# A change to a kernel

A Trainium2 kernel in raw Bass. Each change is traced through the code before it is run; then its result is given, and at the end why.

## The inputs

The reference program's inputs, by name, type and shape:

~~~text
L0_attn_hidden_states: float32 [1, 1024, 256]
L0_attn_Wq: float32 [256, 256]
L0_attn_Wk: float32 [256, 64]
L0_attn_Wv: float32 [256, 64]
L0_attn_Wo: float32 [256, 256]
L0_ffn_gate_w: float32 [60, 256]
L0_ffn_shared_gate_w: float32 [1, 256]
L0_ffn_w13: float32 [60, 352, 256]
L0_ffn_w2: float32 [60, 256, 176]
L0_ffn_se_gate_up_w: float32 [1408, 256]
L0_ffn_se_down_w: float32 [256, 704]
L0_c: float32 [1, 256]
L0_wmod: float32 [256, 1536]
~~~

## The kernel

This version passes the check below. Parts that the changes do not touch are left out, as marked.

~~~python
import concourse.bass as bass
from concourse import mybir
from contextlib import ExitStack
FULL = 30
def blocks_of(full, experts):
    halves = (experts - full) // 2
    pairs = (full + halves) // 2
    blocks, one, two = [], 0, full
    for q in range(pairs):
        blocks.append([one])
        one += 1
        if (q + 1) * halves // pairs > q * halves // pairs:
            blocks.append([two, two + 1])
            two += 2
        else:
            blocks.append([one])
            one += 1
    return blocks + [[r] for r in range(one, full)]
def adaln_layer(nc, x_in, cos_in, sin_in, c_in, wmod_in, wqkv_in, wo_in, wr_in, segu_in, sedn_in,
                w_in, plan_in, h2rows, ychoice, out):
    f32, bf16, i32, u32 = mybir.dt.float32, mybir.dt.bfloat16, mybir.dt.int32, mybir.dt.uint32
    ALU, ACT, AX = mybir.AluOpType, mybir.ActivationFunctionType, mybir.AxisListType
    S, D = x_in.shape
    P = 128
    NT, NC = S // P, D // P
    HD, NH, NG = 16, 16, 4
    HP = 32
    AR = 4 * HD
    BM = 2 * HD
    BR = BM + 2
# ... lines 31 to 44 stand in the diff
    SLAST = ISH - (NSC - 1) * P
    MAXOV = 33
    HOLDS = blocks_of(FULL, NE)
    SPARE = len(HOLDS)
    NBLK = SPARE + 1
    LOADS = [r for held in HOLDS for r in held]
    BLOCK_OF = [b for b, held in enumerate(HOLDS) for r in held]
    EPS = 1e-5
    RING = 10
    BUFS = RING
    XBUFS, FIRST = 2 * RING, RING
# ... lines 56 to 70 left out
    EARLY = NT - 3
    WARM = 16
    AT_BANK, WO_BANK, H2_BANK, LG_BANK, LAST_BANK = (5, 7, 5, 4), (5, 7, 5, 4), (4, 5, 5, 4), (7, 6), 4
    NB = SPARE + MAXOV
    LATE = SPARE % BUFS
    LATE_X = SPARE % XBUFS
    NBP = -(-NB // BUFS) * BUFS
# ... lines 78 to 80 left out
    with ctx:
        def sb(name, shape, dt=f32):
            return ctx.enter_context(nc.sbuf_tensor(name, shape, dt))
        def ps(name, shape):
            return ctx.enter_context(nc.psum_tensor(name, shape, f32))
        def sem(name):
            return ctx.enter_context(nc.semaphore(name))
        x = sb("x", [P, NT, D])
        xh = sb("xh", [P, NT, D])
# ... lines 90 to 93 left out
        QSB = sb("QSB", [P, NT, NH, AR], bf16)
# ... lines 95 to 102 left out
        OT = sb("OT", [P, 512])
        MOD = sb("MOD", [P, 2, D])
        modc = sb("modc", [P, 6, NC])
        wide = sb("wide", [P, NC * 6 * D])
        wqkv = sb("wqkv", [P, NC, QKV])
        wo = sb("wo", [P, NC, D])
        wr = sb("wr", [P, NC, NE + 1])
        segu = sb("segu", [P, NC, 2 * ISH])
        sedn = sb("sedn", [P, NSC, D])
        w = sb("w", [P, RING, WL])
# ... lines 113 to 121 left out
        stats = sb("stats", [P, NT, 6])
# ... lines 123 to 132 left out
        zero = sb("zero", [P, 4], u32)
        tab = sb("tab", [P, 2, NB], u32)
        top = sb("top", [P, NT, 8])
        top_slot = sb("top_slot", [P, NT, 8])
        weight = sb("weight", [P, NT, TOPK])
        sgate = sb("sgate", [P, 2, NT])
        row = sb("row", [P, NT * TOPK], bf16)
        blk = sb("blk", [P, NT * TOPK], bf16)
# ... lines 141 to 148 stand in the diff
        QTf = QT[:, :, :].rearrange("p h s -> p (h s)").bitcast(f32)
        rt = [v[:, 0:16 * (NH + NG) * 4].rearrange("p (k t n) -> p k t n", k=4, t=4)
              for v in (QTf, hT[:, :, :].rearrange("p c s -> p (c s)"))]
        small = wqkv[:, :, :].rearrange("p c n -> p (c n)")
        grid = NT * NE
        probs = SC[:, 0:grid].rearrange("p (t e) -> p t e", t=NT)
        slot = SC[:, grid:2 * grid].rearrange("p (t e) -> p t e", t=NT)
        mask = SC[:, :].bitcast(bf16)[:, 4 * grid:5 * grid].rearrange("p (t e) -> p t e", t=NT)
        gtmp = small[:, 0:2 * D].rearrange("p (k n) -> p k n", k=2)
        AT = qkv[:, :, :].rearrange("p t n -> p (t n)")[:, 0:NT * D].rearrange("p (t n) -> p t n", t=NT)
# ... lines 159 to 175 left out
        XG = carve(P, D, RING) + [qkvf[:, D * b:D * b + D] for b in range(XBUFS - RING)]
        XGT = carve(P, D, 2)
        YS = carve(P, D, 4) + [xhf[:, D * b:D * b + D] for b in range(BUFS - 4)]
        HS, HST = carve(P, 2 * I, 2), carve(P, 4 * P, 2)
        SL = [OT[:, I * b:I * b + I] for b in range(2)]
# ... lines 181 to 188 left out
        who = QTBb[0:NE, 704:705]
        ringf = w[:, :, :].rearrange("p r n -> p (r n)")
        shT_at = [wide[:, 3 * ISH:3 * ISH + NSC * P]] * (NT - 1) + [ringf[:, NT * TOPK * D:NT * TOPK * D + NSC * P]]
        shT_of = [v.rearrange("p (c n) -> p c n", c=NSC) for v in shT_at]
        YG2 = ringf[:, 0:NT * TOPK * D].rearrange("p (t k n) -> p t k n", t=NT, k=TOPK)
        YG = [ringf[:, TOPK * D * t:TOPK * D * (t + 1)].rearrange("p (k n) -> p k n", k=TOPK) for t in range(NT)]
        EP = [ps(f"EP{p}", [P, 2, 512]) for p in range(2)]
        M2 = ps("M2", [P, 2, 512])
# ... lines 197 to 208 stand in the diff
        s_ec, s_crep, s_mod, s_modev, s_modc, s_mod1 = (sem(n) for n in ("s_ec", "s_crep", "s_mod", "s_modev", "s_modc", "s_mod1"))
        s_var, s_h, s_tr, s_trev = (sem(n) for n in ("s_var", "s_h", "s_tr", "s_trev"))
        s_qkv, s_qkvev, s_rope, s_split, s_qs = (sem(n) for n in ("s_qkv", "s_qkvev", "s_rope", "s_split", "s_qs"))
        s_kb, s_qb, s_neg, s_negh, s_div, s_rsum, s_minus1 = (sem(n) for n in ("s_kb", "s_qb", "s_neg", "s_negh", "s_div", "s_rsum", "s_minus1"))
        s_qk, s_qkA, s_turn, s_k1, s_ropes = (sem(n) for n in ("s_qk", "s_qkA", "s_turn", "s_k1", "s_ropes"))
        s_k0 = sem("s_k0")
        m_fill, m_free, a_free, s_negm = sem("m_fill"), sem("m_free"), sem("a_free"), sem("s_negm")
        e_fill, e_done, pv_step = sem("e_fill"), sem("e_done"), sem("pv_step")
        s_at, s_atev, s_wog, s_ao, s_x1 = (sem(n) for n in ("s_at", "s_atev", "s_wog", "s_ao", "s_x1"))
        s_var2, s_h2, s_tr2, s_tr2ev = (sem(n) for n in ("s_var2", "s_h2", "s_tr2", "s_tr2ev"))
        s_lg, s_ld, s_pe, s_mask, s_weight = (sem(n) for n in ("s_lg", "s_ld", "s_pe", "s_mask", "s_weight"))
        s_gate, s_up, s_silu, s_shh, s_shtr, s_shT, s_dn, s_sh = (sem(n) for n in ("s_gate", "s_up", "s_silu", "s_shh", "s_shtr", "s_shT", "s_dn", "s_sh"))
        xg_ld, y_st = [sem(f"xg_ld{b}") for b in range(XBUFS)], [sem(f"y_st{b}") for b in range(BUFS)]
        m_xt, m_xtev, m_gu, m_silu, m_h, m_ht, m_htev, m_y, m_yev = (sem(f"m_{n}") for n in ("xt", "xtev", "gu", "silu", "h", "ht", "htev", "y", "yev"))
        o_ld = sem("o_ld")
        s_yg = [sem(f"s_yg{t}") for t in range(NT)]
        s_fin, out_st, dv, s_gated, s_weighted = sem("s_fin"), sem("out_st"), sem("dv"), sem("s_gated"), sem("s_weighted")
# ... lines 226 to 231 left out
        QK_COUNT, MOD_AT = (6, 6, 8, 8, 10, 12, 13, 15, 16, 16), (1, 1, 2, 3, 4, 4, 5, 6)
# ... lines 233 to 235 left out
        tt1 = slice(NT // 2, NT)
        q1 = qkv[:, tt1, 0:NH * HD].rearrange("p t (h d) -> p t h d", d=HD)
        HALVES = [slice(NT // 2 * h, NT // 2 * (h + 1)) for h in range(2)]
# ... lines 239 to 244 left out
        def rope_parts(tt, lo=0, hi=NH + NG):
            h, n = tt.start // 4, tt.stop - tt.start
            pr = qkv[:, tt, 0:(NH + NG) * HD].rearrange("p t (h i two) -> p t h i two", h=NH + NG, two=2)[:, :, lo:hi]
            cs = [w[:, tt, :].unsqueeze(2).to_broadcast([P, n, hi - lo, 4]) for w in (cosr, sinr)]
            R = [rt[h][:, k, tt.start - 4 * h:tt.stop - 4 * h].rearrange("p t (h i) -> p t h i", i=4)[:, :, lo:hi] for k in range(4)]
            return pr[:, :, :, 0:4, 0], pr[:, :, :, 0:4, 1], cs, R
        def qk_evac(item, bank):
            h, kind, part, j = item
            dst = QT if kind == "Q" else (KT, KTB)[part]
# ... lines 254 to 256 left out
        def _(sp):
            wm = wmod_in.rearrange("(c p) n -> p c n", p=P)
            for h in range(2):
                sp.dma_start(x[:, 4 * h:4 * h + 4, :],
                             x_in[512 * h:512 * h + 512, :].rearrange("(t p) d -> p t d", p=P)).then_inc(ld_x[h], 16)
                if h == 0:
                    sp.dma_start(ccol[:, 0, :], c_in).then_inc(ld_c, 16)
                    sp.dma_start(wmod[:, :, 0:2 * D], wm[:, :, 0:2 * D]).then_inc(ld_mod[0], 16)
            sp.dma_start(wqkv[:, :, :], wqkv_in.rearrange("(c p) n -> p c n", p=P)).then_inc(ld_qkv, 16)
            sp.dma_start(cosr[:, :, :], cos_in).then_inc(ld_rope, 16)
            sp.dma_start(sinr[:, :, :], sin_in).then_inc(ld_rope, 16)
            sp.dma_start(plan[0:NE, :], plan_in).then_inc(ld_plan, 16)
            sp.dma_start(wmod[:, :, 2 * D:6 * D], wm[:, :, 2 * D:6 * D]).then_inc(ld_mod[1], 16)
            sp.dma_start(wo[:, :, :], wo_in.rearrange("(c p) n -> p c n", p=P)).then_inc(ld_wo, 16)
            sp.dma_start(wr[:, :, :], wr_in.rearrange("(c p) n -> p c n", p=P)).then_inc(ld_wr, 16)
            sp.dma_start(segu[:, :, :], segu_in.rearrange("(c p) n -> p c n", p=P)).then_inc(ld_sh, 16)
            sp.dma_start(sedn[:, 0:NSC - 1, :],
                         sedn_in[0:(NSC - 1) * P, :].rearrange("(c p) n -> p c n", p=P)).then_inc(ld_sh, 16)
            sp.dma_start(sedn[P - SLAST:P, NSC - 1, :], sedn_in[(NSC - 1) * P:ISH, :]).then_inc(ld_sh, 16)
# ... lines 276 to 289 stand in the diff
            sp.wait_ge(s_over, 1)
            sp.wait_ge(m_y, BLOCK_OF[NE - RING] + 1)
            overflow_weights(0, ld_w[0])
            nov = sp.value_load(novi[0:1, 0:1], min_val=1, max_val=MAXOV)
            with sp.If(nov > 1):
                with sp.Fori(1, nov) as b:
                    sp.wait_ge(m_yev, b + (NBLK - 1))
                    overflow_weights(b, o_ld)
            for b in range(BUFS):
                if b != LATE:
                    sp.wait_ge(y_st[b], 16 * len(range(b, NBLK, BUFS)))
            sp.wait_ge(y_st[LATE], nov * 16 + 16 * (SPARE // BUFS))
            for t in range(NT):
                sp.dma_start(YG[t], ychoice[TOPK * P * t:TOPK * P * (t + 1), :].rearrange("(p k) n -> p k n", k=TOPK)).then_inc(s_yg[t], 16)
            for n, t in enumerate(LAST_OUT):
                sp.wait_ge(s_fin, n + 1)
                sp.dma_start(out[t * P:(t + 1) * P, :], x[:, t, :]).then_inc(out_st, 16)
            sp.wait_ge(out_st, 16 * NT)
        @block.gpsimd
        def _(pool):
# ... lines 310 to 337 left out
            def minus_max(u):
                g, qh = q_unit(u)
                part = QSB[:, 4 * qh:4 * qh + 4, 4 * g:4 * g + 4, :]
                pool.wait_ge(s_neg, u + 1)
                pool.tensor_copy(part[:, :, :, BM], negm[:, u % 2]).then_inc(s_negh, 1)
                pool.wait_ge(s_negh, u + 1)
                pool.tensor_tensor(part[:, :, :, BM + 1], negm[:, u % 2], part[:, :, :, BM], ALU.subtract).then_inc(s_negm, 1)
            def divide(u):
                g, qh = q_unit(u)
                o = OT[:, :].rearrange("p (t j c) -> p t j c", t=4, j=4)
# ... lines 348 to 361 left out
            def turn_half_1(lo, hi):
                a, b, cs, R = rope_parts(HALVES[1], lo, hi)
# ... lines 364 to 387 left out
            for h in range(2):
                tt = slice(4 * h, 4 * h + 4)
# ... lines 390 to 394 left out
            numbers = small[:, 4 * P:5 * P + 1].bitcast(i32)
# ... lines 396 to 403 left out
            pool.iota(numbers[:, 0:NBP].rearrange("p (a b) -> p a b", b=BUFS), pattern=[[0, NBP // BUFS], [P, BUFS]],
# ... lines 405 to 411 left out
            for h in range(2):
                tt = slice(4 * h, 4 * h + 4)
                pool.wait_ge(s_var2, h + 1)
                pool.tensor_tensor(rstd[:, tt], veps[:, tt], mhalf[:, 0:4], ALU.pow).then_inc(s_rstd, 1)
                if h == 0:
                    pool.wait_ge(ld_sh, 48)
                    pool.wait_ge(s_wog, 2)
                    pool.tensor_tensor(sedn[:, :, :], sedn[:, :, :], MOD[:, 1:2, :].to_broadcast([P, NSC, D]), ALU.mult).then_inc(s_gated, 1)
            pool.wait_ge(ld_plan, 16)
            pool.tensor_copy(planb, plan[0:NE, 0:3].unsqueeze(2).to_broadcast([NE, 3, P])).then_inc(s_plan, 1)
            def rows_of(e, b, done):
                pool.indirect_dma_start(out=XG[b], out_offset=None, in_=h2rows,
                                        in_offset=bass.IndirectOffsetOnAxis(ap=tab[:, 0, e:e + 1], axis=0),
                                        bounds_check=S - 1, oob_is_err=False).then_inc(done, 16)
            def send(e, b):
                pool.indirect_dma_start(out=ychoice, out_offset=bass.IndirectOffsetOnAxis(ap=tab[:, 1, e:e + 1], axis=0),
                                        in_=YS[b], in_offset=None, bounds_check=S * TOPK - 1, oob_is_err=False).then_inc(y_st[b], 16)
# ... lines 429 to 432 left out
            for e in range(NBLK):
                ahead = FIRST + e
                if ahead < NBLK:
# ... lines 436 to 438 left out
                pool.wait_ge(m_yev, e + 1)
                send(e, e % BUFS)
            pool.wait_ge(s_over, 1)
            nov = pool.value_load(novi[0:1, 0:1], min_val=1, max_val=MAXOV)
            with pool.If(nov > 1):
                with pool.Fori(1, nov) as i:
                    n = MAXOV - 1
                    late, spare = tab[:, :, SPARE:NB], small[:, 0:2 * n].bitcast(u32).rearrange("p (k b) -> p k b", k=2)
                    nil = zero[:, 0:1].unsqueeze(2).to_broadcast([P, 2, n])
                    pool.wait_ge(y_st[LATE], i * 16 + 16 * (SPARE // BUFS))
# ... lines 449 to 453 left out
                    rows_of(SPARE, LATE_X, xg_ld[LATE_X])
                    pool.wait_ge(m_yev, i + NBLK)
                    pool.tensor_tensor(zero[:, 2:3], zero[:, 0:1], zero[:, 0:1], ALU.add)
                    send(SPARE, LATE)
        @block.scalar
        def _(act):
# ... lines 460 to 485 left out
            def later_mod(b):
                act.wait_ge(s_mod, b + 2)
                if b == 0:
                    ins = nc.scalar.activation(MOD[:, :, :], BANK[6].rearrange("p (b n) -> p b n", b=2), ACT.Copy)
# ... lines 490 to 509 left out
            def take_output(u):
                act.wait_ge(m_fill, O_FILL[u])
                nc.scalar.activation(OT[:, :], MR[(O_FILL[u] - 1) % 3], ACT.Copy).then_inc(a_free, 1)
            def take_sums(u):
# ... lines 514 to 516 left out
                nc.scalar.activation(OT[:, :], PV, ACT.Copy).then_inc(s_atev, 1)
# ... lines 518 to 526 left out
            def router_exp(h):
                act.wait_ge(s_ld, h + 1)
                tt = slice(4 * h, 4 * h + 4)
# ... lines 530 to 573 left out
            for t in range(2, EARLY):
# ... lines 575 to 587 left out
            def silu(e, b, first=False):
                act.wait_ge(m_gu, e + 1)
                if not first:
                    act.wait_ge(m_h, e - 1)
                nc.scalar.activation(SL[b], BANK[b][:, 0:I], ACT.Silu).then_inc(m_silu, 1)
# ... lines 593 to 606 left out
            with act.If(nov > 1):
                with act.Fori(1, nov) as i:
                    rows_T(i + NBLK, 0)
                    act.wait_ge(m_gu, i + NBLK)
                    act.wait_ge(m_h, i + (NBLK - 1))
                    nc.scalar.activation(SL[0], BANK[0][:, 0:I], ACT.Silu).then_inc(m_silu, 1)
# ... lines 613 to 628 left out
        def _(dve):
# ... lines 630 to 634 left out
            def statistics(h, var_sem):
                for t in range(4 * h, 4 * h + 4):
                    ins = nc.vector.bn_stats(stats[:, t, :], x[:, t, :])
                then(ins)
                for t in range(4 * h, 4 * h + 4):
                    ins = nc.vector.bn_aggr(mv[:, t, :], stats[:, t, :])
                then(ins)
                nc.vector.tensor_scalar(veps[:, 4 * h:4 * h + 4], mv[:, 4 * h:4 * h + 4, 1], EPS, None, ALU.add).then_inc(var_sem, 1)
            def normalise(h, dst, done, each):
                for t in range(4 * h, 4 * h + 4):
                    ins = nc.vector.tensor_scalar(dst[:, t, 0:D], x[:, t, :], mv[:, t, 0:1], rstd[:, t:t + 1], ALU.subtract, ALU.mult)
                    if (t + 1) % each == 0:
                        ins.then_inc(done, 1)
# ... lines 648 to 667 left out
            for i in range(2):
                tt = slice(2 * i, 2 * i + 2)
# ... lines 670 to 737 left out
            for k in range(2):
                g0 = gtmp[:, 0, :]
                g1 = gtmp[:, 1, :]
                nc.vector.tensor_scalar(g0, MOD[:, k, :], 0.0, 2.0, ALU.is_ge, ALU.mult)
                then(nc.vector.scalar_tensor_tensor(out=g1, in0=MOD[:, k, :], scalar=-1.0, in1=MOD[:, k, :], op0=ALU.mult, op1=ALU.max))
                then(nc.vector.tensor_scalar(g1, g1, 0.25, None, ALU.max))
                ins = nc.vector.scalar_tensor_tensor(out=MOD[:, k, :], in0=g0, scalar=-1.0, in1=g1, op0=ALU.add, op1=ALU.mult)
# ... lines 745 to 747 left out
                else:
                    then(ins)
                    dve.wait_ge(ld_wo, 16)
                    nc.vector.tensor_tensor(wo[:, :, :], wo[:, :, :], MOD[:, 0:1, :].to_broadcast([P, NC, D]), ALU.mult).then_inc(s_wog, 1)
            dve.wait_ge(a_free, 2 * U - 1)
            nc.vector.reciprocal(rsum[:, U % 2], OT[:, :].rearrange("p (t j c) -> p t j c", t=4, j=4)[:, :, :, HD]).then_inc(s_rsum, 1)
            def second_norm(h):
                for tp in (2 * h, 2 * h + 1):
# ... lines 756 to 759 left out
                    for t in (2 * tp, 2 * tp + 1):
                        ins = nc.vector.bn_stats(stats[:, t, :], x[:, t, :])
                then(ins)
                for t in range(4 * h, 4 * h + 4):
                    ins = nc.vector.bn_aggr(mv[:, t, :], stats[:, t, :])
# ... lines 765 to 775 left out
            def shared_out(t):
                dve.wait_ge(s_dn, t + 1)
                ins = nc.vector.scalar_tensor_tensor(out=x[:, t, :], in0=BANK[6 + t % 2][:, 0:D], scalar=sgate[:, 0, t:t + 1],
                                                     in1=x[:, t, :], op0=ALU.mult, op1=ALU.add)
                ins.then_inc(s_sh, 1)
                dve.wait_ge(s_sh, t + 1)
# ... lines 782 to 784 left out
            def probabilities(h):
                tt = slice(4 * h, 4 * h + 4)
# ... lines 787 to 796 left out
            def choose(h):
                tt = slice(4 * h, 4 * h + 4)
# ... lines 799 to 825 left out
            dve.wait_ge(ld_plan, 16)
            then(nc.vector.tensor_scalar(reverse, iotaf[:, 0:NE], -1.0, float(NE - 1), ALU.mult, ALU.add))
            shared_mul(2)
            dve.wait_ge(s_count, 1)
# ... lines 830 to 832 left out
            nc.vector.tensor_scalar(ahead_of, key[0:NE, :], key_col, None, ALU.is_lt).then_inc(s_route, 1)
            dve.wait_ge(s_look, 1)
            nc.vector.tensor_scalar(perm, places[0:NE, :], plan[0:NE, 4:5], None, ALU.is_equal).then_inc(s_route, 1)
            dve.wait_ge(s_route, 2)
            then(nc.vector.tensor_tensor(picked, perm, iotaf[0:NE, 0:NE], ALU.mult))
            nc.vector.tensor_reduce(out=who, in_=picked, axis=AX.X, op=ALU.max).then_inc(s_route, 1)
            dve.wait_ge(s_look, 2)
            nc.vector.tensor_copy(order[:, :], BANK[6][0:1, 320:320 + NE]).then_inc(s_route, 1)
            nc.vector.tensor_tensor(over, cnt, shares, ALU.subtract)
            nc.vector.tensor_copy(limit, limits).then_inc(s_route, 1)
            dve.wait_ge(s_route, 5)
# ... lines 844 to 849 left out
            then(nc.vector.tensor_scalar(off, off, float(P), float(P * SPARE), ALU.mult, ALU.add))
# ... lines 851 to 853 left out
            nc.vector.tensor_tensor(slot[:, :, :], late, slots, ALU.add).then_inc(s_route, 1)
            dve.wait_ge(s_route, 6)
            def whole(dst, src, n, first=0, last=None):
                then(nc.vector.tensor_scalar(dst, src, 0.5 * (1 - n) - first, 1.0 / n, ALU.add, ALU.mult))
                then(nc.vector.tensor_scalar(dst, dst, float(3 * 2 ** 22), None, ALU.add))
                then(nc.vector.tensor_scalar(dst if last is None else last, dst, -float(3 * 2 ** 22), None, ALU.add))
            def choices():
                blk4, blkf4, row4 = (v[:, :].rearrange("p (t k) -> p t k", k=TOPK) for v in (blk, blkf, row))
                first = top_slot[:, :, 0:TOPK]
# ... lines 863 to 866 left out
                whole(blkf4, first, P, first=1, last=blk4)
                then(nc.vector.scalar_tensor_tensor(out=row4, in0=blk4, scalar=-float(P), in1=first, op0=ALU.mult, op1=ALU.add))
            def places_by_block(h):
                ch = slice(16 * h, 16 * h + 16)
                nc.vector.tensor_tensor(by_block[:, ch, :], iotab[:, 0:NB].unsqueeze(1).to_broadcast([P, 16, NB]),
                                        blk[:, ch].unsqueeze(2).to_broadcast([P, 16, NB]), ALU.is_equal).then_inc(s_eq, 1)
            def places_by_row(h):
                ch = slice(16 * h, 16 * h + 16)
                nc.vector.tensor_tensor(by_row[:, ch, :], iotab[:, 1:P + 1].unsqueeze(1).to_broadcast([P, 16, P]),
                                        row[:, ch].unsqueeze(2).to_broadcast([P, 16, P]), ALU.is_equal).then_inc(s_one, 1)
            def table():
                both = tabf[:, 0:2, :].rearrange("p k b -> p (k b)")
                hi, lo, none, k, token, tile = (tabf[:, n, :] for n in range(6))
# ... lines 880 to 882 left out
                nc.vector.tensor_scalar(none, lo, 0.0, None, ALU.is_equal)
# ... lines 884 to 886 left out
                then(nc.vector.scalar_tensor_tensor(out=token, in0=tile, scalar=float(P), in1=lo, op0=ALU.mult, op1=ALU.add))
                then(nc.vector.tensor_scalar(token, token, -1.0, None, ALU.add))
                nc.vector.tensor_tensor(lo, token, apart[:, 0:NB], ALU.add)
                then(nc.vector.scalar_tensor_tensor(out=hi, in0=token, scalar=float(TOPK), in1=apart[:, 0:NB], op0=ALU.mult, op1=ALU.add))
                nc.vector.tensor_copy(tab[:, 0, :], lo).then_inc(s_tab, 1)
# ... lines 892 to 910 left out
            ove = QSBf[0:1, 0:MAXOV * NE].rearrange("p (b e) -> p b e", b=MAXOV)
            whose = sm[0:1, 704:704 + MAXOV]
            then(nc.vector.tensor_tensor(ove, inc[0:1, :].unsqueeze(1).to_broadcast([1, MAXOV, NE]),
                                         iotaf[0:1, 0:MAXOV].unsqueeze(2).to_broadcast([1, MAXOV, NE]), ALU.is_le))
            then(nc.vector.reduce_sum(whose, ove, AX.X))
            nc.vector.tensor_scalar(ovei[0:1, 0:MAXOV], whose, float(NE - 1), None, ALU.min).then_inc(s_over, 1)
            def weights_of(t):
                b = t % 2
                then(nc.vector.tensor_tensor(PR[:, b], taken_slot[:, t, :].unsqueeze(1).to_broadcast([P, TOPK, NE]),
                                             top_slot[:, t, 0:TOPK].unsqueeze(2).to_broadcast([P, TOPK, NE]), ALU.is_equal))
                then(nc.vector.tensor_tensor(PR[:, b], PR[:, b], probs[:, t, :].unsqueeze(1).to_broadcast([P, TOPK, NE]), ALU.mult))
# ... lines 922 to 964 stand in the diff
            with dve.If(nov_r > 1):
# ... lines 966 to 972 stand in the diff
                for k in range(TOPK):
                    for t in tiles:
                        ins = nc.vector.scalar_tensor_tensor(out=x[:, t, :], in0=YG[t][:, k, :], scalar=weight[:, t, k:k + 1],
                                                             in1=x[:, t, :], op0=ALU.mult, op1=ALU.add)
                        if k == TOPK - 1 and t in ends:
                            ins.then_inc(s_fin, 1)
                    if k < TOPK - 1 or t not in ends:
                        then(ins)
            def add_up(t):
                both = slice(t, t + 2)
# ... lines 983 to 986 left out
            def last_shared_out(t, ends):
                dve.wait_ge(s_dn, t + 1)
                ins = nc.vector.scalar_tensor_tensor(out=x[:, t, :], in0=BANK[6 + t % 2][:, 0:D], scalar=sgate[:, 0, t:t + 1],
                                                     in1=x[:, t, :], op0=ALU.mult, op1=ALU.add)
                ins.then_inc(s_fin if ends else s_sh, 1)
# ... lines 992 to 1003 left out
        def _(pe):
            mm, tr = nc.tensor.matmul, nc.tensor.transpose
            I_ = ident[:, :]
            def transpose_tiles(src, bank, tp):
                for t in range(2):
                    for c in range(NC):
                        o = (t * NC + c) * P
                        ins = tr(bank[:, o:o + P], src[:, 2 * tp + t, c * P:(c + 1) * P], I_)
                return ins
            def mod_columns(k, bank, parts=((0, 0), (0, 1), (1, 0), (1, 1))):
                for m, d in parts:
                    for c in range(NC):
                        o = (k + m) * D + d * P
                        at = (2 * (k > 0) + m) * NC + d
                        ins = mm(bank[:, at:at + 1], wmod[:, c, o:o + P], ccol[:, 3, c:c + 1], start=c == 0, stop=c == NC - 1)
                return ins
            pe.wait_ge(s_const, 2)
            for n in range(WARM):
                mm(BANK[7].rearrange("p (a n) -> p a n", a=4), onesb[:, :], onesb[:, :].unsqueeze(1).to_broadcast([P, 4, P]), start=True, stop=True)
            pe.wait_ge(s_crep, 1)
            pe.wait_ge(ld_mod[0], 16)
            def keep_busy(n, bank=BANK[7]):
                for _ in range(n):
                    mm(bank[:, P:4 * P].rearrange("p (a n) -> p a n", a=3), onesb[:, :], onesb[:, :].unsqueeze(1).to_broadcast([P, 3, P]), start=True, stop=True)
# ... lines 1028 to 1043 left out
            def later_mod(i):
# ... lines 1045 to 1049 left out
                if i < 4:
                    b, c = divmod(i, NC)
                    k = (2, 5)[b]
                    ins = mm(BANK[6][:, b * D:(b + 1) * D], crep[:, c, :], wmod[:, c, k * D:(k + 1) * D], start=c == 0, stop=c == NC - 1)
# ... lines 1054 to 1057 left out
            def transpose_qk(item, bank, done):
                h, kind, part, j = item
# ... lines 1060 to 1062 left out
                else:
                    pe.wait_ge(*((s_kb, h + 1) if part else (s_k1, 3) if h else (s_split, 4)))
                for i in range(2):
                    for t in range(4):
# ... lines 1067 to 1069 left out
                        elif part == 0:
# ... lines 1071 to 1074 left out
                        for m, src in enumerate(parts):
                            ins = tr(b[n * m:n * m + n, o:o + P], src, identb[:, :])
                ins.then_inc(done, 1)
            def transpose_later(n):
                if n >= 5:
                    pe.wait_ge(s_qkA, n - 4)
                elif n == 4:
                    pe.wait_ge(s_k0, 1)
                transpose_qk(QK[n], BANK[n % 4], s_qk)
            for t in range(NT):
# ... lines 1085 to 1088 left out
                for c in range(NC):
                    ins = mm(BANK[(7 + t) % 8][:, 0:QKV], hT[:, c, t * P:(t + 1) * P], wqkv[:, c, :], start=c == 0, stop=c == NC - 1)
# ... lines 1091 to 1107 left out
            def scores_for_max(k, heads):
# ... lines 1109 to 1111 left out
                for j in heads:
                    rows = slice(AR * (j % 2), AR * (j % 2) + AR)
                    mm(fill(m_free), QT[rows, 2 * g + j // 2, q0:q0 + P], KT[rows, g, 512 * c:512 * c + 512], start=True, stop=True).then_inc(m_fill, 1)
            def transpose_B(u):
# ... lines 1116 to 1119 left out
                for j in range(2):
                    for t in range(4):
                        o = (4 * j + t) * P
                        h = 4 * g + 2 * j
                        ins = tr(b[0:AR + BR, o:o + P], QSB[:, 4 * qh + t, h:h + 2, :].rearrange("p h c -> p (h c)")[:, 0:AR + BR], identb[:, :])
                ins.then_inc(m_fill, 1)
            def transpose_output(u):
# ... lines 1127 to 1131 left out
                for t in range(4):
                    ins = tr(b[:, t * P:(t + 1) * P], OT[:, t * P:(t + 1) * P], I_)
                ins.then_inc(m_fill, 1)
            def scores(n, p):
# ... lines 1136 to 1139 left out
                keys, queries = slice(tt * P, (tt + 1) * P), slice(512 * qh, 512 * qh + 512)
                for i in range(2):
                    rows = slice(AR * i, AR * i + AR)
                    mm(EP[p][:, i, :], KT[rows, g, keys], QT[rows, 2 * g + p, queries], start=True, stop=False)
                for i in range(2):
                    rows = slice(AR * i, AR * i + BR)
                    ins = mm(EP[p][:, i, :], KTB[rows, g, keys], QTB[rows, u % 2, p, :], start=False, stop=True)
                ins.then_inc(e_fill, 1)
            def output(n):
# ... lines 1149 to 1153 left out
                for j in range(4):
                    ins = mm(PV[HP * j:HP * j + HP, :], VA[:, tt, g, :], PT[n % 3][:, j, :], start=tt == 0, stop=tt == NT - 1)
# ... lines 1156 to 1158 left out
            def project(tp, tiles=(0, 1)):
                pe.wait_ge(s_wog, 1)
                pe.wait_ge(s_trev, NT // 2 + tp + 1)
                for t in tiles:
                    for c in range(NC):
                        ins = mm(BANK[WO_BANK[tp]][:, t * D:(t + 1) * D], hT[:, c, (2 * tp + t) * P:(2 * tp + t + 1) * P],
# ... lines 1165 to 1170 left out
            for k in range(LEAD):
                if k == NT // 2:
                    pe.wait_ge(s_qkA, QK.index((1, "K", 0, 0)))
                first, last = (QK_COUNT[k - 1] if k else 2), QK_COUNT[k]
                scores_for_max(k, (2, 3))
                mods = [i for i, at in enumerate(MOD_AT) if at == k]
                for i in mods[:1]:
                    later_mod(i)
                for n in range(first, (first + last + 1) // 2):
                    transpose_later(n)
                scores_for_max(k, (0, 1))
                for n in range((first + last + 1) // 2, last):
# ... lines 1183 to 1237 left out
            def logits(tiles):
                for t in tiles:
                    pe.wait_ge(s_tr2ev, t // 2 + 1)
                    for c in range(NC):
                        ins = mm(BANK[LG_BANK[t // 4]][:, t * (NE + 1):(t + 1) * (NE + 1)], h2T[:, c, t * P:(t + 1) * P], wr[:, c, :],
                                 start=c == 0, stop=c == NC - 1)
                return ins
            def shared_half(t, part, a):
                for c in range(NC):
                    o = part * ISH + a * SHH
                    ins = mm(EP[part][:, a, 0:SHH], h2T[:, c, t * P:(t + 1) * P], segu[:, c, o:o + SHH], start=c == 0, stop=c == NC - 1)
                return ins
            def shared_in(t, part, done):
                if t:
                    pe.wait_ge(s_shh if part else s_silu, t)
                shared_half(t, part, 0)
                shared_half(t, part, 1).then_inc(done, 1)
# ... lines 1255 to 1276 left out
            def counts_and_ranks():
                pe.wait_ge(s_mask, 2)
                for t in range(NT):
                    mm(BANK[6][:, 0:NE], onesb[:, :], mask[:, t, :], start=t == 0, stop=t == NT - 1)
                for t in range(NT):
                    ins = mm(BANK[6][0:NE, 64:65], mask[:, t, :], onesb[:, 0:1], start=t == 0, stop=t == NT - 1)
                ins.then_inc(s_count, 1)
                mm(BANK[7][:, 0:NT * NE].rearrange("p (t e) -> p t e", t=NT), upper[:, :], mask, start=True, stop=False)
                for t in range(NT - 1):
                    n = NT - 1 - t
                    mm(BANK[7][:, (t + 1) * NE:NT * NE].rearrange("p (t e) -> p t e", t=n), onesb[:, :],
                       mask[:, t, :].unsqueeze(1).to_broadcast([P, n, NE]), start=False, stop=False)
            def places():
                pe.wait_ge(s_route, 1)
                mm(BANK[6][:, 128:128 + NE], onesb[0:NE, :], ahead_of, start=True, stop=True).then_inc(s_look, 1)
            def shares():
                pe.wait_ge(s_plan, 1)
                pe.wait_ge(s_route, 2)
                mm(BANK[7][:, 0:NT * NE].rearrange("p (t e) -> p t e", t=NT), planb[:, 0, :], perm.unsqueeze(1).to_broadcast([NE, NT, NE]),
                   start=False, stop=True)
                for k in (1, 2):
                    mm(BANK[6][:, 128 + 64 * k:128 + 64 * k + NE], planb[:, k, :], perm, start=True, stop=True)
                pe.wait_ge(s_route, 3)
                mm(BANK[6][0:1, 320:320 + NE], who, identb[0:NE, 0:NE], start=True, stop=True).then_inc(s_look, 1)
            def shared_T(t):
# ... lines 1302 to 1304 left out
                for c in range(NSC):
                    o = min(c * P, ISH - P)
                    ins = tr(BANK[4 + c // 4][:, (c % 4) * P:(c % 4 + 1) * P], shh[t % 2][:, o:o + P], I_)
                ins.then_inc(s_shtr, 1)
            def shared_chunks(t, chunks):
                for c in chunks:
                    ins = mm(BANK[6 + t % 2][:, 0:D], shT_of[t][:, c, :], sedn[:, c, :], start=c == 0, stop=c == NSC - 1)
                return ins
            def shared_down(t):
# ... lines 1314 to 1316 left out
                if t >= 2:
                    pe.wait_ge(s_sh, t - 1)
                else:
                    pe.wait_ge(s_route, 5 + t)
# ... lines 1321 to 1330 left out
            def cells(h):
# ... lines 1332 to 1337 left out
                for i in range(16 * h, 16 * h + 16):
                    ins = mm(BANK[5][:, 256:256 + 2 * NB], by_row[:, i, :], values[:, i].rearrange("p v b -> p (v b)"),
# ... lines 1340 to 1356 left out
            def rows(b, q, ld, n):
                pe.wait_ge(ld, n)
                for c in range(NC):
                    ins = tr(BANK[2 + b][:, c * P:(c + 1) * P], XG[q][:, c * P:(c + 1) * P], I_)
                ins.then_inc(m_xt, 1)
            def lanes_of(e):
                held = [k for k in range(NE) if BLOCK_OF[k] == e] if e < SPARE else [NE]
                n = P // len(held)
                return [(k % RING, k // RING + 1, n * i, n) for i, k in enumerate(held)]
            alone = [(0, 0, 0, P)]
            def gate_up(e1, b, lanes):
# ... lines 1368 to 1374 stand in the diff
                                 start=c == 0, stop=c == NC - 1)
# ... lines 1376 to 1404 stand in the diff
                rows(e % 2, r, xg_ld[r], 16 * (e // XBUFS + 1))
            def transposed(e):
                if e >= 2:
                    pe.wait_ge(m_xtev, e - 1)
                rows_of(e)
            def blocks_down(q, split):
                blocks = [lanes_of(2 * q), lanes_of(2 * q + 1)]
                return [halves_of(lanes) for lanes in blocks] if split else blocks
            def has_shared(q):
                return len(lanes_of(2 * q + 1)) > 1
            transposed(0)
            transposed(1)
            shared_down(EARLY - 1)
            for q in range(NBLK // 2):
                e, b = 2 * q, q % 2
                if q:
                    pe.wait_ge(m_h, e - 1)
                gate_up(e + 1, 0, lanes_of(e))
                if q:
                    hidden_T(e, 1 - b)
                if e + 2 < NBLK:
# ... lines 1426 to 1455 stand in the diff
            shared_in(6, 0, s_gate)
            shared_T(5)
            shared_in(6, 1, s_up)
            pe.wait_ge(m_yev, NBLK)
            shared_down(5)
            shared_in(7, 0, s_gate)
            shared_T(6)
            shared_in(7, 1, s_up)
# ... lines 1464 to 1468 left out
def kernel(**inputs):
    import numpy as np
    import concourse.bacc as bacc
    from concourse.bass_utils import run_bass_kernel_spmd
    a = {k[3:]: np.asarray(v) for k, v in inputs.items()}
    S, D = a["attn_hidden_states"].shape[1:]
    P, NC = 128, D // 128
    E, I2, _ = a["ffn_w13"].shape
    I = I2 // 2
    half = 8
    inv = (np.float32(1.0) / np.float32(10000.0) ** (np.arange(0, half, 2, dtype=np.float32) / np.float32(half))).astype(np.float32)
    ang = np.arange(S, dtype=np.float32)[:, None] * inv[None, :]
    table = lambda f: np.ascontiguousarray(f(ang).astype(np.float32).reshape(S // P, P, half // 2).transpose(1, 0, 2))
    arrays = {
        "x": a["attn_hidden_states"][0],
        "cos": table(np.cos), "sin": table(np.sin),
        "c": a["c"][0].reshape(NC, P).T,
        "wmod": a["wmod"],
        "wqkv": np.concatenate([a["attn_Wq"], a["attn_Wk"], a["attn_Wv"]], axis=1),
        "wo": a["attn_Wo"],
        "wr": np.concatenate([a["ffn_gate_w"], a["ffn_shared_gate_w"]], axis=0).T,
# ... lines 1490 to 1502 stand in the diff
        for i, r in enumerate(held):
            share = P // len(held)
            plan[r, 0:3] = P * b + share * i, P * b + share * i + share, share
    plan[:, 3], plan[:, 4] = np.arange(E)[::-1], np.arange(E)
    arrays["plan"] = plan
    arrays = {k: np.ascontiguousarray(v) for k, v in arrays.items()}
    nc = bacc.Bacc("TRN2", target_bir_lowering=False, num_devices=1)
    f32 = mybir.dt.float32
    args = [nc.dram_tensor("in_" + k, v.shape, f32, kind="ExternalInput").ap() for k, v in arrays.items()]
    tables = [nc.dram_tensor(k, shape, f32, kind="Internal").ap() for k, shape in
              (("h2rows", (S, D)), ("ychoice", (S * 4, D)))]
    o = nc.dram_tensor("out", (S, D), f32, kind="ExternalOutput").ap()
    adaln_layer(nc, *args, *tables, o)
    r = run_bass_kernel_spmd(nc, [{"in_" + k: v for k, v in arrays.items()}], core_ids=[0])
    return np.asarray(r.results[0]["out"]).reshape(1, S, D)
~~~

## The check

Each version is built for the chip and then run in the instruction-level simulator with its race detector on. The run must end, and the outputs must be finite and agree with the reference within bounds. A version can fail by a data race, a semaphore race, a deadlock, NaN or inf, wrong values, a read of memory that it has not written, or a refusal by the build. The simulator fills memory that was never written with NaN and refuses most reads of bytes that still belong to an earlier tile.

## Change 1, to the kernel above

~~~diff
--- before.py
+++ after.py
@@ -31,14 +31,11 @@
     NP = NH // 2
     QKV = (NH + 2 * NG) * HD
     NE, TOPK = 60, 4
-    I = (w_in.shape[2] - D - D // 2) // (2 * NC)
+    I = (w_in.shape[2] - 2 * D) // (2 * NC)
     I13 = 2 * I
-    OWN = 112
-    REST = I - OWN
-    OWN_AT = (0, I + REST)
-    HALF = P // 2
-    W_OWN, W_REST = NC * I13, NC * I13 + D
-    WL = W_REST + D // 2
+    HK = I // 2
+    W_2 = NC * I13
+    WL = W_2 + 2 * D
     ISH = segu_in.shape[1] // 2
     SHH = ISH // 2
     NSC = (ISH + P - 1) // P
@@ -141,8 +138,8 @@
         blkf = sb("blkf", [P, NT * TOPK])
         iotab = sb("iotab", [P, P + 1], bf16)
         novi = sb("novi", [1, 1], i32)
-        ovei = sb("ovei", [1, MAXOV + 1], i32)
-        order = sb("order", [1, NE], i32)
+        ovei = stats[:, :, :].rearrange("p t n -> p (t n)").bitcast(i32)[0:1, 0:MAXOV + 1]
+        order = OT[:, :].bitcast(i32)[0:1, 2 * I:2 * I + NE]
         KSA = SC[:, :].bitcast(bf16)[:, 0:NT * NG * 3 * HD].rearrange("p (t g c) -> p t g c", t=NT, g=NG)
         KSB = QS[:, NT * NH * AR:NT * NH * AR + NT * NG * AR].rearrange("p (t g c) -> p t g c", t=NT, g=NG)
         crep = OT[:, 0:NC * P].rearrange("p (c n) -> p c n", c=NC)
@@ -197,12 +194,12 @@
         PM = ps("PM", [P, 2, 512])
         BANK = [EP[0][:, 0], EP[0][:, 1], EP[1][:, 0], EP[1][:, 1], M2[:, 0], M2[:, 1], PM[:, 0], PM[:, 1]]
         PV = BANK[6]
-        YP = [PM[:, :, P * i:P * i + P] for i in range(2)]
+        Y = [BANK[6], BANK[7]]
         MR = [BANK[4], BANK[5], BANK[7]]
         ld_x, ld_c, ld_rope, ld_mod = [sem("ld_x0"), sem("ld_x1")], sem("ld_c"), sem("ld_rope"), [sem("ld_mod0"), sem("ld_mod1")]
         ld_qkv, ld_wo, ld_wr, ld_sh = sem("ld_qkv"), sem("ld_wo"), sem("ld_wr"), sem("ld_sh")
         ld_w = [sem(f"ld_w{r}") for r in range(RING)]
-        ld_plan, s_plan, s_count, s_look, s_route, m_rest = (sem(n) for n in ("ld_plan", "s_plan", "s_count", "s_look", "s_route", "m_rest"))
+        ld_plan, s_plan, s_count, s_look, s_route = (sem(n) for n in ("ld_plan", "s_plan", "s_count", "s_look", "s_route"))
         s_eq, s_one, s_lo, s_hi, s_cells, s_read, s_tab = (sem(n) for n in ("s_eq", "s_one", "s_lo", "s_hi", "s_cells", "s_read", "s_tab"))
         h2_st, s_zero, m_next, s_over = sem("h2_st"), sem("s_zero"), sem("m_next"), sem("s_over")
         s_ident, s_const, s_iota, s_pad, s_rstd, s_va = (sem(n) for n in ("s_ident", "s_const", "s_iota", "s_pad", "s_rstd", "s_va"))
@@ -276,14 +273,17 @@
             for h in range(2):
                 sp.wait_ge(s_h2, h + 1)
                 sp.dma_start(h2rows[512 * h:512 * h + 512, :].rearrange("(t p) d -> p t d", p=P), AT[:, 4 * h:4 * h + 4, :]).then_inc(h2_st, 16)
+            def weights(x, r, done):
+                sp.dma_start(w[:, r, 0:W_2], w_in[bass.ds(x, 1), :, 0:W_2].rearrange("e p n -> p (e n)")).then_inc(done, 16)
+                sp.dma_start(w[0:HK, r, W_2:WL], w_in[bass.ds(x, 1), 0:HK, W_2:WL].rearrange("e p n -> p (e n)")).then_inc(done, 16)
             def load(k):
                 x = sp.value_load(order[0:1, LOADS[k]:LOADS[k] + 1], min_val=0, max_val=NE - 1)
                 if k >= RING:
                     sp.wait_ge(m_y, BLOCK_OF[k - RING] + 1)
-                sp.dma_start(w[:, k % RING, :], w_in[bass.ds(x, 1), :, :].rearrange("e p n -> p (e n)")).then_inc(ld_w[k % RING], 16)
+                weights(x, k % RING, ld_w[k % RING])
             def overflow_weights(b, done):
                 x = sp.value_load(ovei[0:1, bass.ds(b, 1)], min_val=0, max_val=NE - 1)
-                sp.dma_start(w[:, 0, :], w_in[bass.ds(x, 1), :, :].rearrange("e p n -> p (e n)")).then_inc(done, 16)
+                weights(x, 0, done)
             sp.wait_ge(s_route, 4)
             for k in range(NE):
                 load(k)
@@ -922,43 +922,34 @@
                 nc.vector.reduce_sum(weight[:, t, :], PR[:, b], AX.X).then_inc(s_weight, 1)
             def hidden_T(p1, b, experts=2):
                 dve.wait_ge(m_ht, p1)
-                H = BANK[4 + b]
-                nc.vector.tensor_copy(HST[b][0:OWN, 0:experts * P], H[0:OWN, 0:experts * P]).then_inc(m_htev, 1)
                 for i in range(experts):
-                    here, there = slice(REST * i, REST * i + REST), slice(REST * (1 - i), REST * (1 - i) + REST)
-                    nc.vector.tensor_copy(HST[b][there, 3 * P:4 * P], H[here, 2 * P:3 * P])
-                nc.vector.tensor_copy(HST[b][0:experts * REST, 2 * P:3 * P], H[0:experts * REST, 2 * P:3 * P]).then_inc(m_rest, 1)
+                    nc.vector.tensor_copy(HST[b][0:HK, 2 * P * i:2 * P * (i + 1)], BANK[4 + b][0:HK, 2 * P * i:2 * P * (i + 1)]).then_inc(m_htev, 1)
             def hidden(e1, b, pb):
                 dve.wait_ge(m_silu, e1)
-                if b == 0:
-                    nc.vector.tensor_tensor(HS[pb][:, 0:I], SL[b], BANK[b][:, I:2 * I], ALU.mult).then_inc(m_h, 1)
-                else:
-                    nc.vector.tensor_tensor(HS[pb][:, I:I + REST], SL[b][:, OWN:I], BANK[b][:, I + OWN:2 * I], ALU.mult)
-                    nc.vector.tensor_tensor(HS[pb][:, I + REST:2 * I], SL[b][:, 0:OWN], BANK[b][:, I:I + OWN], ALU.mult).then_inc(m_h, 1)
-            def result(e, k, sent, i, until):
+                nc.vector.tensor_tensor(HS[pb][:, I * b:I * b + I], SL[b], BANK[b][:, I:2 * I], ALU.mult).then_inc(m_h, 1)
+            def result(k, sent, y, until):
                 dve.wait_ge(m_y, until)
                 if sent is not None:
                     dve.wait_ge(y_st[k % BUFS], sent)
-                nc.vector.tensor_tensor(YS[k % BUFS].rearrange("p (d n) -> p d n", d=NC), YP[i],
-                                        MOD[:, 1, :].rearrange("p (d n) -> p d n", d=NC), ALU.mult).then_inc(m_yev, 1)
+                nc.vector.tensor_tensor(YS[k % BUFS], y, MOD[:, 1, :], ALU.mult).then_inc(m_yev, 1)
             def results(q):
                 for i in range(2):
                     e = 2 * q + i
-                    result(e, e, 16 * (e // BUFS) if e >= BUFS else None, i, 2 * q + 2)
+                    result(e, 16 * (e // BUFS) if e >= BUFS else None, Y[q % 2][:, D * i:D * i + D], e + 1)
             shared_out(EARLY - 1)
             for q in range(NBLK // 2):
                 e, b = 2 * q, q % 2
-                if q >= 2:
-                    results(q - 2)
                 if q >= 1:
                     hidden_T(q, 1 - b)
                 hidden(e + 1, 0, b)
+                if q >= 2:
+                    results(q - 2)
                 hidden(e + 2, 1, b)
                 if 2 <= q < NT + 2:
                     weights_of(q - 2)
             last = (NBLK // 2) % 2
+            hidden_T(NBLK // 2, 1 - last)
             results(NBLK // 2 - 2)
-            hidden_T(NBLK // 2, 1 - last)
             results(NBLK // 2 - 1)
             dve.wait_ge(s_over, 1)
             nov_r = dve.value_load(novi[0:1, 0:1], min_val=1, max_val=MAXOV)
@@ -966,7 +957,7 @@
                 with dve.Fori(1, nov_r) as i:
                     hidden(i + NBLK, 0, last)
                     hidden_T(i + NBLK // 2, last, experts=1)
-                    result(i + (NBLK - 1), LATE, i * 16 + 16 * (SPARE // BUFS), 0, i + NBLK)
+                    result(LATE, i * 16 + 16 * (SPARE // BUFS), Y[last][:, 0:D], i + NBLK)
             def combine(tiles, ends):
                 for t in tiles:
                     dve.wait_ge(s_yg[t], 16)
@@ -1368,7 +1359,7 @@
                 pe.wait_ge(m_xtev, e1)
                 for r, loads, lo, n in lanes:
                     if loads:
-                        pe.wait_ge(ld_w[r], 16 * loads)
+                        pe.wait_ge(ld_w[r], 32 * loads)
                 for c in range(NC):
                     for r, loads, lo, n in lanes:
                         ins = mm(BANK[b][lo:lo + n, 0:I13], XGT[b][:, c * P + lo:c * P + lo + n], w[:, r, c * I13:(c + 1) * I13],
@@ -1376,29 +1367,20 @@
                 ins.then_inc(m_gu, 1)
             def hidden_T(e, b, experts=2):
                 pe.wait_ge(m_h, e)
-                H = BANK[4 + b]
-                for i in range(experts):
-                    tr(H[0:OWN, i * P:(i + 1) * P], HS[b][:, OWN_AT[i]:OWN_AT[i] + OWN], I_)
-                tr(H[0:experts * REST, 2 * P:3 * P], HS[b][:, OWN:OWN + experts * REST], I_).then_inc(m_ht, 1)
+                for i in range(2 * experts):
+                    ins = tr(BANK[4 + b][0:HK, i * P:(i + 1) * P], HS[b][:, HK * i:HK * i + HK], I_)
+                ins.then_inc(m_ht, 1)
             def halves_of(lanes):
                 r, loads, lo, n = lanes[0]
                 return lanes if len(lanes) > 1 else [(r, loads, lo, n // 2), (r, loads, lo + n // 2, n // 2)]
-            def down_own(p1, b, blocks):
-                pe.wait_ge(m_htev, p1)
+            def down(first, b, blocks, y):
                 for i, lanes in enumerate(blocks):
-                    for d in range(NC):
+                    pe.wait_ge(m_htev, first + i)
+                    for c in range(2):
                         for r, loads, lo, n in lanes:
-                            mm(BANK[6 + d][lo:lo + n, P * i:P * i + P], HST[b][0:OWN, i * P + lo:i * P + lo + n],
-                               w[0:OWN, r, W_OWN + P * d:W_OWN + P * d + P], start=i == 0, stop=False, skip_group_check=True)
-            def down_rest(p1, b, blocks):
-                pe.wait_ge(m_rest, p1)
-                for i, lanes in enumerate(blocks):
-                    for d in range(NC):
-                        part = slice(HALF * d, HALF * d + HALF)
-                        for r, loads, lo, n in lanes:
-                            o = (2 + (i + d) % 2) * P + lo
-                            ins = mm(BANK[6 + d][lo:lo + n, P * i:P * i + P], HST[b][part, o:o + n], w[part, r, W_REST:WL],
-                                     start=False, stop=True, skip_group_check=True)
+                            o = (2 * i + c) * P + lo
+                            ins = mm(y[lo:lo + n, D * i:D * i + D], HST[b][0:HK, o:o + n],
+                                     w[0:HK, r, W_2 + D * c:W_2 + D * c + D], start=c == 0, stop=c == 1)
                     ins.then_inc(m_y, 1)
             def rows_of(e):
                 r = e % XBUFS
@@ -1426,30 +1408,27 @@
                     transposed(e + 2)
                     transposed(e + 3)
                 gate_up(e + 2, 1, lanes_of(e + 1))
+                if q == 1:
+                    pe.wait_ge(s_sh, EARLY)
+                elif q > 2:
+                    pe.wait_ge(m_yev, e - 4)
                 if q:
-                    if q >= 2:
-                        pe.wait_ge(m_yev, e - 2)
-                    else:
-                        pe.wait_ge(s_sh, EARLY)
-                    down_own(q, 1 - b, blocks_down(q - 1, has_shared(q) or has_shared(q - 1)))
-                    down_rest(q, 1 - b, blocks_down(q - 1, has_shared(q - 1)))
+                    down(e - 1, 1 - b, blocks_down(q - 1, has_shared(q) or has_shared(q - 1)), Y[(q - 1) % 2])
             b = (NBLK // 2) % 2
             hidden_T(NBLK, 1 - b)
             shared_half(EARLY, 1, 1)
-            pe.wait_ge(m_yev, NBLK - 2)
-            down_own(NBLK // 2, 1 - b, blocks_down(NBLK // 2 - 1, False))
-            down_rest(NBLK // 2, 1 - b, blocks_down(NBLK // 2 - 1, False))
+            pe.wait_ge(m_yev, NBLK - 4)
+            down(NBLK - 1, 1 - b, blocks_down(NBLK // 2 - 1, False), Y[1 - b])
             pe.wait_ge(s_over, 1)
             nov = pe.value_load(novi[0:1, 0:1], min_val=1, max_val=MAXOV)
             with pe.If(nov > 1):
                 with pe.Fori(1, nov) as i:
-                    pe.wait_ge(o_ld, i * 16)
+                    pe.wait_ge(o_ld, i * 32)
                     rows(0, LATE_X, xg_ld[LATE_X], i * 16 + 16 * (SPARE // XBUFS + 1))
                     gate_up(i + NBLK, 0, alone)
                     hidden_T(i + NBLK, b, experts=1)
                     pe.wait_ge(m_yev, i + (NBLK - 1))
-                    down_own(i + NBLK // 2, b, [alone])
-                    down_rest(i + NBLK // 2, b, [alone])
+                    down(i + NBLK, b, [alone], Y[b])
                 pe.wait_ge(m_yev, nov + (NBLK - 1))
             shared_in(EARLY, 0, s_gate)
             shared_half(EARLY, 1, 0).then_inc(s_up, 1)
@@ -1490,13 +1469,12 @@
         "segu": a["ffn_se_gate_up_w"].T,
         "sedn": a["ffn_se_down_w"].T,
     }
-    own, rest = 112, I - 112
+    hk = I // 2
     w2 = a["ffn_w2"].transpose(0, 2, 1)
-    row = np.zeros((E, P, NC * I2 + D + D // 2), np.float32)
+    row = np.zeros((E, P, NC * I2 + 2 * D), np.float32)
     row[:, :, 0:NC * I2] = a["ffn_w13"].reshape(E, I2, NC, P).transpose(0, 3, 2, 1).reshape(E, P, NC * I2)
-    row[:, 0:own, NC * I2:NC * I2 + D] = w2[:, 0:own]
-    row[:, 0:rest, NC * I2 + D:] = w2[:, own:I, 0:D // 2]
-    row[:, rest:2 * rest, NC * I2 + D:] = w2[:, own:I, D // 2:D]
+    for c in range(2):
+        row[:, 0:hk, NC * I2 + c * D:NC * I2 + (c + 1) * D] = w2[:, c * hk:(c + 1) * hk]
     arrays["w"] = row
     plan = np.zeros((E, 5), np.float32)
     for b, held in enumerate(blocks_of(FULL, E)):
~~~

### Trace

1. Hunks in order.
 - Constants: `HK = I // 2`, `W_2`, `WL = W_2 + 2 * D`. The OWN/REST split goes.
 - `ovei` becomes a view of `stats`, and `order` a view of `OT`.
 - `YP` (half of each of banks 6 and 7) becomes `Y = [BANK[6], BANK[7]]`. `m_rest` goes.
 - SP: `weights` issues two DMAs per expert on one semaphore.
 - DVE: `hidden_T`, `hidden`, `result` and `results` are rewritten. `results(q - 2)` moves after the first `hidden`, and at the tail after `hidden_T`.
 - PE: `ld_w` is waited at 32 per load, `hidden_T` does 2 transposes per expert, and one `down` replaces `down_own`/`down_rest`. The `m_yev` thresholds drop, and `o_ld` is waited at `i * 32`.
 - Host: `w` rows are repacked.

2. Sizes. The old `HST[b][part, ...]` with HALF = 64 implies REST = 64, so I = 176, I13 = 352, HK = 88. `D // 2` matching a P-wide slice gives D = 256, NC = 2. So W_2 = 704 and WL = 1216 (was 1088). `w` grows 10 × 128 × 4 = 5120 bytes per partition, and 136 + 240 come back from `ovei` and `order`. The total cannot be formed, because many allocations are left out.

3. Blocks. FULL = 30, NE = 60: halves 15, pairs 22. The loop makes 44 blocks, using 29 single experts; the remainder is one. SPARE = 45, NBLK = 46, 23 pairs, `last` = 1.

4. Weights. Does `w[0:HK, r, W_2:WL]` leave rows 88..127 unwritten under a read? `down` reads `w[0:HK, r, W_2 + D * c:...]`, exactly the rows loaded. The host puts `w2[:, c * hk:(c + 1) * hk]` at the same columns, agreeing with the c-th 88-row chunk of the hidden state.

5. Load semaphores. Two DMAs add 32; the wait is `32 * loads`, the full count for both. The Trainium skill's DMA page warns that transfers sharing a semaphore can fill one another's counts, but only a partial threshold is exposed to that. A slot's next load follows `m_y`, hence follows the previous 32. Slot 0 has k = 0,10,..,50 and then `overflow_weights(0, ld_w[0])`: 7 loads, and lane `(0, 7, 0, 128)` waits 224. In the overflow loop, trip i makes `o_ld` 32i, as waited.

6. Views. `order` is OT columns 352..411; `SL` covers 0..351 and OT has 512, so they do not meet. Its writer is `nc.vector.tensor_copy(order[:, :], ...)`, and SP waits `s_route` 4 before reading. `ovei` takes 34 of 48 words of `stats`; 0..32 are written before `s_over`, and SP reads up to index 32. The printed DVE writers of `stats` are the norms, earlier on that queue. Other users of these buffers in left-out lines cannot be judged.

7. Hidden layout. Both blocks write `HS[pb][:, I * b:...]`; four transposes of 88 columns fill bank 4+b, 512 fp32, precisely one bank. DVE copies 256 columns per expert to HST. `down` reads `(2 * i + c) * P + lo`: the same order. `m_htev` is now two per pair: in trip q, `down(e - 1, ...)` waits 2q−1 and 2q, which DVE `hidden_T(q)` provides. Overflow adds one each and waits i + 46. The counts agree.

8. Reuse of HST and HS. At trip q, DVE waits `m_ht >= q`, raised by PE's trip-q transposes. Pair q−3's `down` ran in PE trip q−2, and matmuls complete in program order, so rewriting HST[1−b] is safe. HS[b] from pair q−2 was transposed in trip q−1.

9. Accumulation. Can block 1's `start` in the same bank hurt block 0? The PSUM page says it clears bits and not data; block 0 has finished both c passes by then. Two 64-row lanes lie in different quadrants. No sum is lost.

10. Reuse of Y. Trip q writes `Y[(q - 1) % 2]`, last used by pair q−3. The wait `m_yev >= e - 4` = 2(q−2) covers pairs up to q−3. At q = 3 it asks 2: pair 0. At q = 1 `s_sh >= 5` clears the shared outputs, and q = 2 uses bank 7 later in the same stream. At q = 22 it asks 40, covering pair 19. DVE supplies these in `results(q - 3)` one trip earlier, so no cycle appears.

11. `result` now waits `e + 1` rather than both blocks. While DVE reads block 0 in columns 0..255, may PE still be writing block 1 in columns 256..511 of that same bank? In the loop, `results(q - 2)` comes after `hidden_T(q, 1 - b)`, which waits `m_ht >= q`. PE raises that in trip q, after both blocks of pair q−2 in trip q−1. At q = 2, `m_ht` 2 follows all of pair 0's `down`. The loop is closed by that wait, not by `m_y`.

12. The tail. DVE runs `hidden_T(23, 0)`, which raises `m_htev` to 45 and 46, then `results(21)`, then `results(22)`. Pair 21 is covered: its `down` precedes the final transposes that raised `m_ht` to 23. For pair 22, PE waits `m_yev >= 42` and runs `down(45, 0, ..., Y[0])`. Block 0 writes bank 6 columns 0..255 and raises `m_y` to 45. Block 1 then waits only `m_htev >= 46`, already independent of any result, and writes bank 6 columns 256..511.

13. `result(44's slot, ..., Y[0][:, 0:256], 45)` starts at `m_y >= 45`. No later `m_ht` stands between it and block 1, and nothing makes PE wait for `m_yev` 45 before block 1. So a VectorE read and TensorE writes touch bank 6, all quadrants, unordered. The PSUM page calls any two engines on one bank × quadrant a collision even at disjoint columns. The removed threshold `2 * q + 2` held the read behind both blocks.

14. Remaining: the overflow uses Y[1] with one block, `m_y` i + 46 and `m_yev` i + 45, which order the pair. `shared_down(5)` follows `m_yev` 46.

15. Weighing: sums, counts and layouts agree. The one opening is the last pair's first result against the second block's matmuls in bank 6. It depends on bank-level checking, since the bytes are disjoint; the forecast is a PSUM bank conflict.

Verdict before the run: it fails with a data race (chance of passing: 30 in 100).

### Result

The version failed with a data race.

~~~text
PsumBankConflict: PSUM bank conflict (core 0): DVE READ(PM) and the earlier PE WRITE(PM) both use PSUM bank 6, partitions 0-31, and nothing orders them: the earlier instruction is PE instruction #2372 and engine DVE is only synchronized with PE instructions through #2370.
Prior Instruction I-7425 :  PE Matmult out=[dt.float32@PM_set+256:[[1024, 128], [1, 256]]] in=[dt.float32@w_set+960:[[12160, 88], [1, 256]], dt.float32@QS_set+5184:[[6144, 88], [1, 128]]] start_tensor_calc=False stop_tensor_calc=True tile_size=(128, 128) tile_position=(0, 0)  update:S[m_y]++1
Current Instruction I-4008 : DVE TensorTensor wait:S[y_st4]>=64 out=[dt.float32@xh_set:[[2048, 128], [1, 256]]] in=[dt.float32@PM_set:[[1024, 128], [1, 256]], dt.float32@MOD_set+256:[[512, 128], [1, 256]]] op=AluOpType.mult  update:S[m_yev]++1
~~~

## Trying a fix

Step 13 found it. PE #2372, the `m_y` matmul at `PM_set+256`, is block 45's last; I-4008, waiting `y_st4` >= 64, is block 44's result, reading bank 6 after `e + 1` = 45. The result must wait for both blocks, as `2 * q + 2` did.

~~~diff
--- before.py
+++ after.py
@@ -936,5 +936,5 @@
                 for i in range(2):
                     e = 2 * q + i
-                    result(e, 16 * (e // BUFS) if e >= BUFS else None, Y[q % 2][:, D * i:D * i + D], e + 1)
+                    result(e, 16 * (e // BUFS) if e >= BUFS else None, Y[q % 2][:, D * i:D * i + D], 2 * q + 2)
             shared_out(EARLY - 1)
             for q in range(NBLK // 2):
~~~

For pair 22 the first result waits `m_y` >= 46, after both blocks in bank 6. PE needs only `m_yev` >= 42 and `m_htev` 46 to get there, all signalled earlier by DVE, so no cycle forms. In the loop the new threshold is already met through `m_ht`. The overflow result has one block and its own threshold. The remaining risk is a fault hidden by this one, chiefly in the left-out users of `stats` and `OT`. Chance of passing: 88 in 100.

The patched version passed the check.

The run confirms that `2 * q + 2` removes the reported conflict and that no further fault shows in the check; the patched version was not run on a chip. The patch cures the fault: block 44's result now follows the writes of both blocks. It gives up only the chance for that result to run beside block 45's matmuls, and the rest of the change stays. The result need not be the side that waits: a PE wait for `m_yev` >= 45 before block 45's first matmul would also order the two accesses. That was not run.

## Why change 1 failed

The deciding rule, from the Trainium skill's PSUM page, is that accesses by two engines must be ordered per bank and quadrant, even at disjoint columns. Before the change, `results` passed `2 * q + 2` as `until`, which put each result behind both blocks of its pair.

A chip would be harmed if the accesses overlap: the page reports `PSUM_COLLISION`, status 1004, with mostly wrong read data. Whether they overlap here was not run.

The trace in hindsight. Steps 12 and 13 decided it, and they hold.

Step 15's doubt, whether checking is by bank, is settled: the columns are disjoint and the checker objects. Step 11's closure of the loop trips agrees with the message naming the last pair.

Step 2's space total and step 6's other users of `stats` and `OT` rested on left-out lines; the patched version keeps those views and the larger `w`, and passes.

To carry over. When two blocks' PSUM outputs share a bank and quadrant and a change lowers the reader's wait to the first block, check every trip, the tail above all, for some other wait that orders the read and the second block's matmuls, whichever of them comes first.
